# Moving the pair-sum and low-part work of the projection's last chunk from GPSIMD to VectorE

A Trainium2 kernel in raw Bass, reviewed for correctness before it was run.

## The reference

~~~python
import numpy as np
import jax
import jax.numpy as jnp
def _softmax(x, axis=-1):
    return jax.nn.softmax(x, axis=axis)
def _gelu(x):
    return jax.nn.gelu(x, approximate=True)
def _silu(x):
    return jax.nn.silu(x)
def _sigmoid(x):
    return jax.nn.sigmoid(x)
def _layernorm(x, axis=-1, eps=1e-05):
    m = jnp.mean(x, axis=axis, keepdims=True)
    v = jnp.var(x, axis=axis, keepdims=True)
    return (x - m) / jnp.sqrt(v + eps)
def _scatter_add(tgt, idx, src, axis=0):
    return tgt.at[idx].add(src)
def _segment_sum(src, seg, n):
    return jax.ops.segment_sum(src, seg, n)
kernel_name = 'mk_macaron_d1_jaxref_r8_68ff08'
def setup_inputs(seed: int=0):
    np.random.seed(seed)
    _w = jnp.asarray
    def _L0_attn_setup():
        import jax, jax.numpy as jnp
        import numpy as np
        D_MODEL = 128
        N_HEADS = 16
        D_K = D_MODEL // N_HEADS
        THETA = 10000.0
        def _rope(x, pos):
            half = D_K // 2
            inv_freq = THETA ** (-jnp.arange(0, half, dtype=jnp.float32) * 2.0 / D_K)
            ang = pos[:, None].astype(jnp.float32) * inv_freq[None, :]
            cos, sin = (jnp.cos(ang), jnp.sin(ang))
            x1, x2 = (x[..., 0::2], x[..., 1::2])
            r1 = x1 * cos - x2 * sin
            r2 = x1 * sin + x2 * cos
            out = jnp.stack([r1, r2], axis=-1).reshape(x.shape)
            return out
        key = jax.random.key(seed)
        ks = jax.random.split(key, 5)
        b, s = (4, 256)
        sc = 1.0 / np.sqrt(D_MODEL)
        return {'x': jax.random.normal(ks[0], (b, s, D_MODEL), dtype=jnp.float32), 'Wq': jax.random.normal(ks[1], (D_MODEL, D_MODEL), dtype=jnp.float32) * sc, 'Wk': jax.random.normal(ks[2], (D_MODEL, D_MODEL), dtype=jnp.float32) * sc, 'Wv': jax.random.normal(ks[3], (D_MODEL, D_MODEL), dtype=jnp.float32) * sc, 'Wo': jax.random.normal(ks[4], (D_MODEL, D_MODEL), dtype=jnp.float32) * sc}
    _L0_attn_in = _L0_attn_setup()
    def _L0_ffn_setup():
        import jax, jax.numpy as jnp
        import numpy as np
        B, S, D, F, E = (4, 256, 128, 512, 8)
        LN_EPS = 1e-05
        key = jax.random.key(seed)
        ks = jax.random.split(key, 6)
        sc = 0.02
        return {'x': jax.random.normal(ks[0], (B, S, D), dtype=jnp.float32), 'Wr': jax.random.normal(ks[1], (D, E), dtype=jnp.float32) * sc, 'br': jnp.zeros((E,), jnp.float32), 'ln_g': jnp.ones((D,), jnp.float32), 'ln_b': jnp.zeros((D,), jnp.float32), 'W1': jax.random.normal(ks[2], (E, D, F), dtype=jnp.float32) * sc, 'b1': jnp.zeros((E, F), jnp.float32), 'W2': jax.random.normal(ks[3], (E, F, D), dtype=jnp.float32) * sc, 'b2': jnp.zeros((E, D), jnp.float32)}
    _L0_ffn_in = _L0_ffn_setup()
    _d = {'L0_attn_x': _L0_attn_in['x'], 'L0_attn_Wq': _L0_attn_in['Wq'], 'L0_attn_Wk': _L0_attn_in['Wk'], 'L0_attn_Wv': _L0_attn_in['Wv'], 'L0_attn_Wo': _L0_attn_in['Wo'], 'L0_ffn_Wr': _L0_ffn_in['Wr'], 'L0_ffn_br': _L0_ffn_in['br'], 'L0_ffn_ln_g': _L0_ffn_in['ln_g'], 'L0_ffn_ln_b': _L0_ffn_in['ln_b'], 'L0_ffn_W1': _L0_ffn_in['W1'], 'L0_ffn_b1': _L0_ffn_in['b1'], 'L0_ffn_W2': _L0_ffn_in['W2'], 'L0_ffn_b2': _L0_ffn_in['b2']}
    _x0 = _d['L0_attn_x']
    _d['L0_attn_x'] = jax.random.normal(jax.random.fold_in(jax.random.key(seed), 1), (4, 1024, 128), dtype=_x0.dtype)
    del _x0
    return _d
def reference(L0_attn_x, L0_attn_Wq, L0_attn_Wk, L0_attn_Wv, L0_attn_Wo, L0_ffn_Wr, L0_ffn_br, L0_ffn_ln_g, L0_ffn_ln_b, L0_ffn_W1, L0_ffn_b1, L0_ffn_W2, L0_ffn_b2):
    def _L0_attn_ref(x, Wq, Wk, Wv, Wo):
        import jax, jax.numpy as jnp
        import numpy as np
        D_MODEL = 128
        N_HEADS = 16
        D_K = D_MODEL // N_HEADS
        THETA = 10000.0
        def _rope(x, pos):
            half = D_K // 2
            inv_freq = THETA ** (-jnp.arange(0, half, dtype=jnp.float32) * 2.0 / D_K)
            ang = pos[:, None].astype(jnp.float32) * inv_freq[None, :]
            cos, sin = (jnp.cos(ang), jnp.sin(ang))
            x1, x2 = (x[..., 0::2], x[..., 1::2])
            r1 = x1 * cos - x2 * sin
            r2 = x1 * sin + x2 * cos
            out = jnp.stack([r1, r2], axis=-1).reshape(x.shape)
            return out
        b, s, _ = x.shape
        pos = jnp.arange(s)
        def split_heads(t):
            return t.reshape(b, s, N_HEADS, D_K).transpose(0, 2, 1, 3).reshape(b * N_HEADS, s, D_K)
        q = split_heads(x @ Wq.T)
        k = split_heads(x @ Wk.T)
        v = split_heads(x @ Wv.T)
        q = _rope(q, pos)
        k = _rope(k, pos)
        score = jnp.einsum('bqd,bkd->bqk', q, k)
        causal = jnp.tril(jnp.ones((s, s), dtype=bool))
        score = jnp.where(causal[None], score, -jnp.inf)
        attn = jax.nn.softmax(score / jnp.sqrt(jnp.float32(D_K)), axis=-1)
        out = jnp.einsum('bqk,bkd->bqd', attn, v)
        out = out.reshape(b, N_HEADS, s, D_K).transpose(0, 2, 1, 3).reshape(b, s, D_MODEL)
        return out @ Wo.T
    def _L0_ffn_ref(x, Wr, br, ln_g, ln_b, W1, b1, W2, b2):
        import jax, jax.numpy as jnp
        import numpy as np
        B, S, D, F, E = (4, 256, 128, 512, 8)
        LN_EPS = 1e-05
        tokens_shape = x.shape[:-1]
        xt = x.reshape(-1, x.shape[-1])
        router_logits = xt @ Wr + br
        router_probs = jax.nn.softmax(router_logits, axis=-1)
        gates = jnp.max(router_probs, axis=-1, keepdims=True)
        idx = jnp.argmax(router_probs, axis=-1)
        onehot = jax.nn.one_hot(idx, E, dtype=xt.dtype)
        mu = jnp.mean(xt, axis=-1, keepdims=True)
        var = jnp.mean(jnp.square(xt - mu), axis=-1, keepdims=True)
        xn = (xt - mu) * jax.lax.rsqrt(var + LN_EPS) * ln_g + ln_b
        h = jnp.einsum('te,td,edf->tf', onehot, xn, W1) + b1[idx]
        h = jax.nn.relu(h)
        y = jnp.einsum('te,tf,efd->td', onehot, h, W2) + b2[idx]
        y = y * gates
        return y.reshape(tokens_shape + (y.shape[-1],))
    x = L0_attn_x
    x = x + 0.5 * _L0_ffn_ref(_layernorm(x, axis=-1), L0_ffn_Wr, L0_ffn_br, L0_ffn_ln_g, L0_ffn_ln_b, L0_ffn_W1, L0_ffn_b1, L0_ffn_W2, L0_ffn_b2)
    x = x + _L0_attn_ref(_layernorm(x, axis=-1), L0_attn_Wq, L0_attn_Wk, L0_attn_Wv, L0_attn_Wo)
    x = x + 0.5 * _L0_ffn_ref(_layernorm(x, axis=-1), L0_ffn_Wr, L0_ffn_br, L0_ffn_ln_g, L0_ffn_ln_b, L0_ffn_W1, L0_ffn_b1, L0_ffn_W2, L0_ffn_b2)
    return x
_drawn_inputs = setup_inputs
def setup_inputs(seed=0):
    import zlib
    import numpy as np
    out = dict(_drawn_inputs(seed))
    spreads = {'L0_ffn_br': (0.0, 0.381),
     'L0_ffn_ln_g': (1.0, 0.6),
     'L0_ffn_ln_b': (0.0, 0.8),
     'L0_ffn_b1': (0.0, 0.8),
     'L0_ffn_b2': (0.0, 0.452)}
    factors = {'L0_ffn_Wr': 2.753, 'L0_ffn_W1': 4.869, 'L0_ffn_W2': 3.81}
    for name, (base, spread) in spreads.items():
        noise = np.random.default_rng([zlib.crc32(name.encode()), seed]).standard_normal(out[name].shape)
        drawn = base * np.exp(spread * noise) if base else spread * noise
        out[name] = jnp.asarray(drawn.astype(out[name].dtype))
    for name, factor in factors.items():
        out[name] = (out[name] * factor).astype(out[name].dtype)
    return out
~~~

## The kernel before

This version passed the check below.

Parts that the change does not touch are left out, as marked.

~~~python
from contextlib import ExitStack, contextmanager
import numpy as np
import concourse.bass as bass
from concourse import mybir
F32 = mybir.dt.float32
BF16 = mybir.dt.bfloat16
U32 = mybir.dt.uint32
I32 = mybir.dt.int32
ALU = mybir.AluOpType
ACT = mybir.ActivationFunctionType
AX = mybir.AxisListType
B, S, D = 4, 1024, 128
H, DK = 16, 8
E, F = 8, 512
P = 128
NT = B * S // P
TB = S // P
FB = F // P
NS = NT + E
EPS = 1e-5
SCALE = DK ** -0.5
NEG = -1e30
QH = 4
NST = B * H // QH
RW = QH * DK
KINDS = 3
PR = KINDS * KINDS * DK
MR = KINDS
CH = 512
NCH = S // CH
CB = CH // P
TW = 2 * D + 1
HALF_GATE = 2 * D
W1W, W2W = F + FB, FB * D + D
LR = 8
WARM = 18
GATHER_AHEAD = 4
RING = 3
CONST = {}
# ... lines 40 to 44 left out
CONST_W = _at
# ... lines 46 to 69 left out
@contextmanager
def steps(eng, start, end, step):
    with eng.Fori(start // step, end // step) as i:
        yield i * step
def wait(eng, sem, value):
    if isinstance(value, int) and value <= 0:
        return
    eng.wait_ge(sem, value)
class Chain:
    def __init__(self, eng, sem):
        self.eng, self.sem, self.n = eng, sem, 0
    def __call__(self, ins):
        self.n += 1
        ins.then_inc(self.sem, 1)
        self.eng.wait_ge(self.sem, self.n)
class Kept:
    pass
def build(nc, x, Wp, Wr, br, ln, Wb1, W2, b2, const, out):
    ctx = ExitStack()
    with ctx:
        def sb(name, shape, dt=F32):
            return ctx.enter_context(nc.sbuf_tensor(name, shape, dt))
# ... lines 92 to 116 left out
        n.q_dram = nc.dram_tensor("q_split", (KINDS * DK, NCH, B * H, CH), BF16, kind="Internal").ap()
        n.k_dram = nc.dram_tensor("k_split", (KINDS * DK, B * H, S), BF16, kind="Internal").ap()
        n.rows_dram = [nc.dram_tensor(f"rows{r}", (B * S, TW), F32, kind="Internal").ap() for r in range(2)]
        n.x_dram = nc.dram_tensor("x_after_first", (B * S, D), F32, kind="Internal").ap()
        def sem(name):
            return ctx.enter_context(nc.semaphore(name))
# ... lines 123 to 132 left out
HEAD_W = CONST["cos"][0]
def setup(nc, n):
    with ExitStack() as ctx:
        block = ctx.enter_context(nc.Block())
        def load_x(eng, b):
            eng.dma_start(n.tok[:, b * TB:(b + 1) * TB, 0:D],
                          n.x[b].rearrange("(n p) d -> p n d", p=P)).then_inc(n.x_loaded[b], 16)
        @block.sync
# ... lines 141 to 159 left out
LOADS = 5
def first_block_pool(nc, pool, n):
    pool.wait_ge(n.table_loaded, 16)
    link = Chain(pool, n.ring_init)
    link(nc.gpsimd.tensor_copy(n.maskb[:, :], n.c("mask")))
    for r in range(RING):
        link(nc.gpsimd.memset(n.ks[r][64:PR + MR, :], 1.0))
        link(nc.gpsimd.memset(n.vs[r][:, :, :, DK + 1:], 0.0))
        link(nc.gpsimd.memset(n.vs[r][:, :, :, DK:DK + 1], 1.0))
def warm_up(nc, pe, n, ps, times):
    with pe.Fori(0, times) as _:
        for k in range(4):
            nc.tensor.matmul(ps[:, :], n.onesb[:, :], n.onesb[:, :], start=True, stop=True)
def token_stats(nc, dve, n, stat_done, link, ready):
# ... lines 174 to 179 left out
    even, odd, sq_even, sq_odd = (n.stats[:, :, k] for k in (1, 4, 2, 5))
    link(nc.vector.tensor_tensor(mean, even, odd, ALU.add))
    link(nc.vector.tensor_scalar(mean, mean, 0.5, None, ALU.mult))
    link(nc.vector.tensor_tensor(var, sq_even, sq_odd, ALU.add))
    link(nc.vector.tensor_tensor(even, even, odd, ALU.subtract))
    link(nc.vector.scalar_tensor_tensor(even, even, 0.25, even, ALU.mult, ALU.mult))
    link(nc.vector.scalar_tensor_tensor(var, var, 1.0 / D, even, ALU.mult, ALU.add))
def rsqrt(nc, dve, link, out, var, shifted, root, corr, square_ready, root_ready, turn):
    nc.vector.tensor_scalar(shifted[:, :], var, EPS, None, ALU.add).then_inc(square_ready, 1)
    dve.wait_ge(root_ready, turn)
    link(nc.vector.reciprocal(out[:, :], root[:, :]))
    link(nc.vector.tensor_tensor(corr[:, :], out[:, :], out[:, :], ALU.mult))
    link(nc.vector.tensor_tensor(corr[:, :], corr[:, :], shifted[:, :], ALU.mult))
    link(nc.vector.tensor_scalar(corr[:, :], corr[:, :], -0.5, 1.5, ALU.mult, ALU.add))
    link(nc.vector.tensor_tensor(out[:, :], out[:, :], corr[:, :], ALU.mult))
def root_of(nc, act, root, shifted, square_ready, root_ready, turn):
    act.wait_ge(square_ready, turn)
    nc.scalar.activation(root[:, :], shifted[:, :], ACT.Sqrt).then_inc(root_ready, 1)
def ffn(nc, n, r, target):
    NCHK = NT // 4
    outer = ExitStack()
    with outer:
        def sb(name, shape, dt=F32):
            return outer.enter_context(nc.sbuf_tensor(f"f{r}_{name}", shape, dt))
# ... lines 204 to 215 left out
        with ExitStack() as ctx:
            def sem(name):
                return ctx.enter_context(nc.semaphore(f"f{r}_{name}"))
            psT = [ctx.enter_context(nc.psum_tensor(f"f{r}_psT{i}", [P, 512], F32)) for i in range(2)]
            psL = ctx.enter_context(nc.psum_tensor(f"f{r}_psL", [P, NT, E], F32))
            psR = ctx.enter_context(nc.psum_tensor(f"f{r}_psR", [P, NT, E], F32))
            psC = ctx.enter_context(nc.psum_tensor(f"f{r}_psC", [P, E], F32))
            psW = ctx.enter_context(nc.psum_tensor(f"f{r}_psW", [P, P], F32))
            slot_is = ctx.enter_context(nc.sbuf_tensor(f"f{r}_slot_is", [P, NT, P], BF16))
            tile_is, tile_lo, tile_hi = (ctx.enter_context(nc.sbuf_tensor(f"f{r}_{k}", [P, NT, NS], BF16))
                                         for k in ("tile_is", "tile_lo", "tile_hi"))
            place = [ctx.enter_context(nc.sbuf_tensor(f"f{r}_place{i}", [P, NT], U32)) for i in range(2)]
            numf = [ctx.enter_context(nc.sbuf_tensor(f"f{r}_numf{i}", [P, NS], F32)) for i in range(2)]
            psN = [ctx.enter_context(nc.psum_tensor(f"f{r}_psN{i}", [P, NS], F32)) for i in range(2)]
# ... lines 230 to 240 left out
            def _(dve):
# ... lines 242 to 250 left out
                for t in range(NT):
                    nc.vector.tensor_scalar(n.shared[:, t, :], n.tok[:, t, 0:D], n.mean[:, t:t + 1],
                                            scale[:, t:t + 1],
                                            ALU.subtract, ALU.mult).then_inc(normed, 1)
                logit, other, rank = lg
                dve.wait_ge(logits_done, NT)
# ... lines 257 to 260 left out
                link(nc.vector.tensor_tensor(logit[:, :, :], logit[:, :, :],
                                             n.brb[:, :].unsqueeze(1).to_broadcast([P, NT, E]), ALU.add))
                top, pick = small[4], small[5]
                link(nc.vector.reduce_max(top[:, :], logit[:, :, :], AX.X))
# ... lines 265 to 269 left out
                nc.vector.tensor_tensor(onehot[:, :, :], pick[:, :].unsqueeze(2).to_broadcast([P, NT, E]),
                                        rampb, ALU.is_equal).then_inc(onehot_ready, 1)
                nc.vector.tensor_tensor(logit[:, :, :], logit[:, :, :], topb, ALU.subtract).then_inc(shifted, 1)
                dve.wait_ge(exp_done, 1)
                link(nc.vector.reduce_sum(top[:, :], logit[:, :, :], AX.X))
# ... lines 275 to 286 left out
                link(nc.vector.scalar_tensor_tensor(rank[:, :, :],
                                                    first[:, :].unsqueeze(1).to_broadcast([P, NT, E]), float(P),
                                                    psR[:, :, :], ALU.mult, ALU.add))
                link(nc.vector.tensor_tensor(rank[:, :, :], rank[:, :, :], onehot[:, :, :], ALU.mult))
                link(nc.vector.reduce_sum(pick[:, :], rank[:, :, :], AX.X))
# ... lines 292 to 294 left out
                link(nc.vector.tensor_copy(slot[:, :], place[1][:, :]))
                link(nc.vector.tensor_tensor(tile_start[:, :], pick[:, :], slot[:, :], ALU.subtract))
                link(nc.vector.tensor_scalar(tile_start[:, :], tile_start[:, :], 1.0 / P, None, ALU.mult))
                link(nc.vector.tensor_tensor(tile_is[:, :, :], tile_start[:, :].unsqueeze(2).to_broadcast([P, NT, NS]),
# ... lines 299 to 302 left out
                for q in range(0, NT, TB):
                    nc.vector.tensor_tensor(slot_is[:, q:q + TB, :],
                                            slot[:, q:q + TB].unsqueeze(2).to_broadcast([P, TB, P]),
                                            n.c("slot").unsqueeze(1).to_broadcast([P, TB, P]),
                                            ALU.is_equal).then_inc(slots_found, 1)
                link(nc.vector.tensor_tensor(first[:, :], first[:, :], ntile[:, :], ALU.add))
                link(nc.vector.tensor_tensor(te[:, :, :], first[0:1, :].unsqueeze(1).to_broadcast([1, NS, E]),
                                             n.c("tile", 1).unsqueeze(2).to_broadcast([1, NS, E]), ALU.is_le))
# ... lines 311 to 313 left out
                dve.wait_ge(numbers_done, 1)
                link(nc.vector.tensor_scalar(numf[0][:, :], psN[1][:, :], float(P), float(B * S), ALU.mult, ALU.add))
                link(nc.vector.tensor_tensor(numf[0][:, :], numf[0][:, :], psN[0][:, :], ALU.add))
                link(nc.vector.tensor_scalar(numf[1][:, :], numf[0][:, :], float(B * S - 1), None, ALU.min))
                nc.vector.tensor_copy(number[:, :], numf[0][:, :])
# ... lines 319 to 386 left out
            if r == 0:
                @block.gpsimd
                def _(pool):
                    first_block_pool(nc, pool, n)
        with ExitStack() as ctx:
            def sem(name):
                return ctx.enter_context(nc.semaphore(f"g{r}_{name}"))
            def psum(name, width):
                return ctx.enter_context(nc.psum_tensor(f"g{r}_{name}", [P, width], F32))
            def ring(name, count, width):
                return [ctx.enter_context(nc.sbuf_tensor(f"g{r}_{name}{i}", [P, width], F32)) for i in range(count)]
# ... lines 398 to 408 left out
            block = ctx.enter_context(nc.Block())
            def run(eng, step):
                for t in range(-GATHER_AHEAD, LR):
                    step(t, t % LR)
                with steps(eng, LR, NS - LR, LR) as t:
                    for k in range(LR):
                        step(t + k, k)
                for t in range(NS - LR, NS + 3):
                    step(t, t % LR)
            def there(t):
                return not isinstance(t, int) or 0 <= t < NS
            def expert_of(eng, t):
                return eng.value_load(tile_expert[0:1, ds(t, 1)], min_val=0, max_val=E - 1)
            @block.tensor
            def _(pe):
# ... lines 424 to 475 left out
            def _(dve):
# ... lines 477 to 480 left out
                        nc.vector.tensor_copy(w1s[k % 4][:, :], n.w1[:, ds(e, 1), :]).then_inc(w1_ready, 1)
                def bias_hidden(t, k):
                    if there(t):
                        dve.wait_ge(h_done, t + 1)
                        wait(dve, h_ready, t - 1)
                        nc.vector.tensor_tensor(
                            hid[k % 2][:, :].rearrange("p (f t) -> p f t", f=FB),
                            psH[k % 2][:, :].rearrange("p (f t) -> p f t", f=FB),
                            w1s[k % 4][:, F:].unsqueeze(2).to_broadcast([P, FB, P]), ALU.add).then_inc(h_biased, 1)
                def weigh(t, k):
                    if there(t):
                        dve.wait_ge(y_done, t + 1)
                        nc.vector.tensor_tensor(yb[k % 2][:, :], psY[k % 2][:, :], w2s[k % 4][:, FB * D:],
                                                ALU.add).then_inc(y_biased, 1)
                def add_x(t, k):
                    if there(t):
                        if not (isinstance(t, int) and t < 4):
                            before = (k - 4) % LR
                            dve.wait_ge(y_stored[before], (t - 4 - before) * (16 // LR) + 16)
                        dve.wait_ge(y_biased, t + 1)
                        nc.vector.scalar_tensor_tensor(ys[k % 4][:, :], yb[k % 2][:, :], row[k][:, HALF_GATE:HALF_GATE + 1],
                                                       row[k][:, 0:D], ALU.mult, ALU.add).then_inc(y_ready, 1)
                def step(t, k):
                    bias_hidden(t, k)
                    weigh(t - 1, (k - 1) % LR)
                    first_weights(t + 2, (k + 2) % LR)
                    add_x(t - 1, (k - 1) % LR)
                run(dve, step)
            @block.gpsimd
            def _(pool):
                def gather(t, k):
                    if there(t):
                        wait(pool, y_stored[k], (t - k) * (16 // LR))
                        pool.indirect_dma_start(
                            out=row[k][:, :], out_offset=None, in_=n.rows_dram[r][:, :],
                            in_offset=bass.IndirectOffsetOnAxis(ap=there_number[:, t:t + 1],
                                                                axis=0)).then_inc(loaded[k], 16)
                def back(t, k):
                    if there(t):
                        pool.wait_ge(y_ready, t + 1)
                        pool.indirect_dma_start(
                            out=target, out_offset=bass.IndirectOffsetOnAxis(
                                ap=number[:, t:t + 1], axis=0),
                            in_=ys[k % 4][:, :], in_offset=None, bounds_check=B * S - 1,
                            oob_is_err=False).then_inc(y_stored[k], 16)
                def step(t, k):
                    gather(t + GATHER_AHEAD, (k + GATHER_AHEAD) % LR)
                    back(t - 1, (k - 1) % LR)
                for t in range(-GATHER_AHEAD, NS + 1):
                    step(t, t % LR)
                for k in range(LR):
                    pool.wait_ge(y_stored[k], 16 * (NS // LR))
STACK_DMAS = 1 + KINDS * NCH
def load_stacks(sp, n, s, q, k, loaded):
    sp.dma_start(k[0:PR, :], n.k_dram[:, ds(s * QH, QH), :].rearrange("d h t -> d (h t)")
                 .unsqueeze(0).to_broadcast([KINDS, KINDS * DK, QH * S])).then_inc(loaded, 16)
    for ch in range(NCH):
        for kind in range(KINDS):
            sp.dma_start(q[kind * KINDS * DK:(kind + 1) * KINDS * DK, ch * QH * CH:(ch + 1) * QH * CH],
                         n.q_dram[kind * DK:(kind + 1) * DK, ch, ds(s * QH, QH), :]
                         .rearrange("d h t -> d (h t)").unsqueeze(0)
                         .to_broadcast([KINDS, DK, QH * CH])).then_inc(loaded, 16)
def project(nc, n):
    NC8 = B * NCH
    QB = H // QH
    with ExitStack() as ctx:
        def sb(name, shape, dt=F32):
            return ctx.enter_context(nc.sbuf_tensor(f"p_{name}", shape, dt))
        def psum(name):
            return ctx.enter_context(nc.psum_tensor(f"p_{name}", [P, CH], F32))
        def sem(name):
            return ctx.enter_context(nc.semaphore(f"p_{name}"))
        small = [sb(f"small{i}", [P, NT]) for i in range(3)]
        an = [sb(f"an{i}", [P, CB, D]) for i in range(2)]
        anT = [sb(f"anT{i}", [P, CH]) for i in range(2)]
        rot = [[sb(f"rot{i}{k}", [P, CH]) for k in range(2)] for i in range(2)]
        tmp = [[sb(f"tmp{i}{k}", [P, CH]) for k in range(2)] for i in range(2)]
        rest = [[sb(f"rest{i}{k}", [P, CH]) for k in range(2)] for i in range(2)]
        part = [[[sb(f"part{i}{k}{m}", [P, CH], BF16) for m in range(KINDS)] for k in range(2)] for i in range(2)]
        psA, psV = psum("psA"), psum("psV")
        psP = [[psum(f"psP{i}{k}") for k in range(2)] for i in range(2)]
        stat_done, chain, square_ready, root_ready, normed, turned, turned_copied, v_done, v_copied = (
            sem(k) for k in ("stat_done", "chain", "square_ready", "root_ready", "normed", "turned",
                             "turned_copied", "v_done", "v_copied"))
        proj_done, rotated, summed, hi_done, rest_done, mid_done, lo_done = (
            [sem(f"{k}{i}") for i in range(2)] for k in (
                "proj_done", "rotated", "summed", "hi_done", "rest_done", "mid_done", "lo_done"))
        x_back = [sem(f"x_back{b}") for b in range(B)]
        split_stored = [[sem(f"split_stored{i}{k}") for k in range(2)] for i in range(2)]
        block = ctx.enter_context(nc.Block())
        @block.vector
        def _(dve):
            link = Chain(dve, chain)
            token_stats(nc, dve, n, stat_done, link, x_back)
            rsqrt(nc, dve, link, n.rstd, n.var[:, :], *small, square_ready, root_ready, 1)
            def normalise(g, k):
                wait(dve, turned, g - 1)
                for j in range(CB):
                    last = nc.vector.tensor_scalar(an[k][:, j, :], n.tok[:, ds(g * CB + j, 1), 0:D],
                                                   n.mean[:, ds(g * CB + j, 1)], n.rstd[:, ds(g * CB + j, 1)],
                                                   ALU.subtract, ALU.mult)
                last.then_inc(normed, 1)
            def rotate(g, k):
                for i in range(2):
                    dve.wait_ge(proj_done[i], g + 1)
                    wait(dve, rest_done[i], g - 1)
                    nc.vector.tensor_tensor(rot[i][k][:, :], psP[i][0][:, :], n.c("cos")[:, k * CH:(k + 1) * CH],
                                            ALU.mult)
                    nc.vector.tensor_tensor(tmp[i][k][:, :], psP[i][1][:, :], n.c("sin")[:, k * CH:(k + 1) * CH],
                                            ALU.mult).then_inc(rotated[i], 1)
            def subtract_hi(g, k):
                for i in range(2):
                    dve.wait_ge(hi_done[i], g + 1)
                    wait(dve, lo_done[i], g - 1)
                    nc.vector.tensor_tensor(rest[i][k][:, :], rot[i][k][:, :], part[i][k][0][:, :],
                                            ALU.subtract).then_inc(rest_done[i], 1)
            normalise(0, 0)
            normalise(1, 1)
            normalise(2, 0)
            rotate(0, 0)
            normalise(3, 1)
            rotate(1, 1)
            subtract_hi(0, 0)
            with steps(dve, 2, NC8 - 2, 2) as g:
                normalise(g + 2, 0)
                rotate(g, 0)
                subtract_hi(g - 1, 1)
                normalise(g + 3, 1)
                rotate(g + 1, 1)
                subtract_hi(g, 0)
            rotate(NC8 - 2, 0)
            subtract_hi(NC8 - 3, 1)
            rotate(NC8 - 1, 1)
            subtract_hi(NC8 - 2, 0)
            subtract_hi(NC8 - 1, 1)
        @block.tensor
        def _(pe):
            def turn(g, k):
                pe.wait_ge(normed, g + 1)
                wait(pe, turned_copied, g)
                for j in range(CB):
                    last = nc.tensor.transpose(psA[:, j * P:(j + 1) * P], an[k][:, j, :], n.c("ident"))
                last.then_inc(turned, 1)
            def products(g, k):
                pe.wait_ge(turned_copied, g + 1)
                for i in range(2):
                    wait(pe, rotated[i], g)
                    for m in range(2):
                        last = nc.tensor.matmul(psP[i][m][:, :], n.wproj[:, 2 * i + m, :], anT[k][:, :],
                                                start=True, stop=True)
                    last.then_inc(proj_done[i], 1)
                wait(pe, v_copied, g)
                for j in range(CB):
                    last = nc.tensor.matmul(psV[:, j * P:(j + 1) * P], anT[k][:, j * P:(j + 1) * P],
                                            n.wproj[:, 4, :], start=True, stop=True)
                last.then_inc(v_done, 1)
            turn(0, 0)
            turn(1, 1)
            products(0, 0)
            with steps(pe, 0, NC8 - 2, 2) as g:
                turn(g + 2, 0)
                products(g + 1, 1)
                turn(g + 3, 1)
                products(g + 2, 0)
            products(NC8 - 1, 1)
        @block.scalar
        def _(act):
            root_of(nc, act, small[1], small[0], square_ready, root_ready, 1)
            def copy_turned(g, k):
                act.wait_ge(turned, g + 1)
                wait(act, v_done, g - 1)
                nc.scalar.activation(anT[k][:, :], psA[:, :], ACT.Copy).then_inc(turned_copied, 1)
            def values(g, k):
                act.wait_ge(v_done, g + 1)
                nc.scalar.activation(n.vals[:, ds((g - k) * 2, QB), k * CB:(k + 1) * CB, :],
                                     psV[:, :].rearrange("p (j q r) -> p q j r", j=CB, q=QB),
                                     ACT.Copy).then_inc(v_copied, 1)
            def hi(g, k):
                for i in range(2):
                    act.wait_ge(summed[i], g + 1)
                    wait(act, split_stored[i][k], 16 * KINDS // 2 * (g - k))
                    nc.scalar.activation(part[i][k][0][:, :], rot[i][k][:, :], ACT.Copy).then_inc(hi_done[i], 1)
            def mid(g, k):
                for i in range(2):
                    act.wait_ge(rest_done[i], g + 1)
                    nc.scalar.activation(part[i][k][1][:, :], rest[i][k][:, :], ACT.Copy).then_inc(mid_done[i], 1)
            copy_turned(0, 0)
            copy_turned(1, 1)
            values(0, 0)
            copy_turned(2, 0)
            hi(0, 0)
            values(1, 1)
            copy_turned(3, 1)
            mid(0, 0)
            hi(1, 1)
            with steps(act, 2, NC8 - 2, 2) as g:
                values(g, 0)
                copy_turned(g + 2, 0)
                mid(g - 1, 1)
                hi(g, 0)
                values(g + 1, 1)
                copy_turned(g + 3, 1)
                mid(g, 0)
                hi(g + 1, 1)
            values(NC8 - 2, 0)
            mid(NC8 - 3, 1)
            hi(NC8 - 2, 0)
            values(NC8 - 1, 1)
            mid(NC8 - 2, 0)
            hi(NC8 - 1, 1)
            mid(NC8 - 1, 1)
        @block.gpsimd
        def _(pool):
            def add_pairs(g, k):
                for i in range(2):
                    pool.wait_ge(rotated[i], g + 1)
                    nc.gpsimd.tensor_tensor(rot[i][k][:, :], rot[i][k][:, :], tmp[i][k][:, :],
                                            ALU.add).then_inc(summed[i], 1)
            def subtract_mid(g, k):
                for i in range(2):
                    pool.wait_ge(mid_done[i], g + 1)
                    nc.gpsimd.tensor_tensor(part[i][k][2][:, :], rest[i][k][:, :], part[i][k][1][:, :],
                                            ALU.subtract).then_inc(lo_done[i], 1)
            add_pairs(0, 0)
            add_pairs(1, 1)
            with steps(pool, 2, NC8, 2) as g:
                for k in range(2):
                    subtract_mid(g - 2 + k, k)
                    add_pairs(g + k, k)
            subtract_mid(NC8 - 2, 0)
            subtract_mid(NC8 - 1, 1)
        @block.sync
        def _(sp):
            for b in range(B):
                sp.dma_start(n.tok[:, b * TB:(b + 1) * TB, 0:D],
                             n.x_dram[b * S:(b + 1) * S, :].rearrange("(n p) d -> p n d", p=P)).then_inc(x_back[b], 16)
            def keep(g):
                for k in range(2):
                    for i in range(2):
                        sp.wait_ge(lo_done[i], g + k + 1)
                        for m in range(KINDS):
                            rows = slice(m * DK, (m + 1) * DK)
                            if i == 0:
                                there = n.q_dram[rows, k, ds(g * (H // 2), H), :]
                            else:
                                there = n.k_dram[rows, ds(g * (H // 2), H), k * CH:(k + 1) * CH]
                            sp.dma_start(there.rearrange("d h t -> h d t"),
                                         part[i][k][m][:, :]).then_inc(split_stored[i][k], 16)
            with steps(sp, 0, NC8, 2) as g:
                keep(g)
            load_stacks(sp, n, 0, n.qs[0], n.ks[0], n.first_stack_loaded)
            for i in range(2):
                for k in range(2):
                    sp.wait_ge(split_stored[i][k], 16 * KINDS * NC8 // 2)
def attention(nc, n):
    units = []
    for ch in range(NCH):
        for j in range((ch + 1) * CB):
            q0 = max(j * P, ch * CH)
            units.append((ch, j, q0, (ch + 1) * CH - q0))
    UN = len(units)
    SC = UN * QH
    diagonal = [u for u, (ch, j, q0, w) in enumerate(units) if j * P == q0]
    half_start = [0, CB]
    half_end = [CB, UN]
    tiles = [((h, h + 1), i) for i in range(CB) for h in range(0, QH, 2)]
    HALF_TILES = len(tiles)
    tiles += [((h,), i) for i in range(CB, TB) for h in range(QH)]
    MT = len(tiles)
    tile_cost = [len(heads) * (i + 1) * P + 120 for heads, i in tiles]
    tile_total = sum(tile_cost)
    att_total = sum(2 * w * QH for _, _, _, w in units)
    def plan(first, last):
        found, att, tile = [], 0, 0
        def spread():
            nonlocal tile
            while not last and tile < MT and sum(tile_cost[:tile + 1]) * att_total <= att * tile_total + AHEAD:
                found.append(("tile", tile, 0))
                tile += 1
        for u in range(UN):
            w = units[u][3]
            for h in range(QH):
                found.append(("score", u, h))
                att += w
                if h == 1:
                    if u >= LAG:
                        found.append(("weigh", u - LAG, 0))
                        att += QH * units[u - LAG][3]
                    elif not first:
                        found.append(("weigh", u - LAG, 1))
                        att += QH * units[u - LAG + UN][3]
                spread()
            for at, what, arg, there in EXTRAS:
                if at == u and (there or not (first if arg == 1 and what == "turn_out" else last)):
                    found.append((what, arg, 0))
        att = att_total * 2
        spread()
        return found
    def uses(first, last):
        return [(0, what, arg) for what, arg, _ in plan(first, last) if what in ("tile", "turn_max", "turn_out")]
    LAG = 2
    AHEAD = tile_total * tile_cost[0] // 2
    EXTRAS = [(1, "turn_max", 1, True), (3, "turn_out", 1, False), (7, "turn_out", 0, True),
              (8, "turn_max", 0, False)]
    before_loop = [(0, "tile", t) for t in range(MT // 2)] + [(0, "turn_max", 0)]
    before_loop += [(0, "tile", t) for t in range(MT // 2, MT)]
    USES = len(uses(False, False))
    def base(s, first):
        return len(before_loop) if first else len(before_loop) + len(uses(True, False)) + (s - 1) * USES
    PARITY = base(1, False) % 2
    assert USES % 2 == 0
    def q_col(h, q):
        return (q // CH * QH + h) * CH + q % CH
    with ExitStack() as ctx:
        def sb(name, shape, dt=F32):
            return ctx.enter_context(nc.sbuf_tensor(f"a_{name}", shape, dt))
        def psum(name, width):
            return ctx.enter_context(nc.psum_tensor(f"a_{name}", [P, width], F32))
        def sem(name):
            return ctx.enter_context(nc.semaphore(f"a_{name}"))
        qs = n.qs + [sb(f"qs{i}", [PR + MR, QH * S], BF16) for i in range(1, RING)]
        ks, vs = n.ks, n.vs
        MP = KINDS * QH * CB
# ... lines 804 to 816 left out
        QB = H // QH
# ... lines 818 to 823 left out
        block = ctx.enter_context(nc.Block())
        def run(eng, stage):
            stage(0, 0, 0, True, False)
            with eng.Fori(0, (NST - 4) // RING) as i:
                for k in range(1, RING + 1):
                    stage(i * RING + k, k % RING, i + k // RING, False, False)
# ... lines 830 to 955 left out
        def _(dve):
# ... lines 957 to 1002 left out
            normalise(NST - 1, 1, end, psS[end % 2])
        @block.gpsimd
        def _(pool):
            half_ready = {}
            for what, found in (("first", uses(True, False)), ("middle", uses(False, False))):
                for half, t in ((0, HALF_TILES - 1), (1, MT - 1)):
                    half_ready[what, half] = [k for k, (_, w, a) in enumerate(found) if (w, a) == ("tile", t)][0] + 1
            def split(s, half, count, order):
                pool.wait_ge(use_read, count)
                wait(pool, maxT_ready, 2 * s + half)
                src = rowmax[:, :, half * CB:(half + 1) * CB]
                done = order * 4
                def link(ins, k):
                    ins.then_inc(split_chain, 1)
                    pool.wait_ge(split_chain, done + k)
                zero = zeros[:, :, :]
                link(nc.gpsimd.tensor_tensor(maxpart[:, 0, :, :], zero, src, ALU.subtract), 1)
                link(nc.gpsimd.tensor_tensor(maxrest[0][:, :, :], src, maxpart[:, 0, :, :], ALU.add), 2)
                link(nc.gpsimd.tensor_tensor(maxpart[:, 1, :, :], zero, maxrest[0][:, :, :], ALU.subtract), 3)
                link(nc.gpsimd.tensor_tensor(maxrest[1][:, :, :], maxrest[0][:, :, :], maxpart[:, 1, :, :],
                                             ALU.add), 4)
                nc.gpsimd.tensor_tensor(maxpart[:, 2, :, :], zero, maxrest[1][:, :, :],
                                        ALU.subtract).then_inc(split_done, 1)
            def values(s, r):
                wait(pool, pv_done, (s - RING + 1) * UN + 1)
                nc.gpsimd.tensor_copy(vs[r][:, :, :, 0:DK],
                                      n.vals[:, ds(s, 1), :, :].rearrange("p s j (h d) -> p (s j) h d", h=QH)
                                      ).then_inc(v_ready, 1)
            def mask(s, u):
                pool.wait_ge(exp_done, s * SC + (u + 1) * QH)
                part = prob[:, u % RING, :, 0:P]
                nc.gpsimd.tensor_tensor(gate[:, u:u + 1], zeros[0:1, 0, 0:1], zeros[0:1, 0, 1:2], ALU.add)
                nc.gpsimd.affine_select(out=part, in_=part, compare_op=ALU.is_ge, fill=0.0, base=0,
                                        pattern=[[0, QH], [1, P]], channel_multiplier=-1).then_inc(masked, 1)
            def stage(s, r, turn, first, last):
# ... lines 1038 to 1044 left out
                if not last:
                    split(s + 1, 1, base(s, first) + half_ready["first" if first else "middle", 1], 2 * s + 3)
            pool.wait_ge(cleared, 1)
            nc.gpsimd.tensor_copy(vs[0][:, :, :, 0:DK],
                                  n.vals[:, 0, :, :].rearrange("p j (h d) -> p j h d", h=QH)).then_inc(v_ready, 1)
            split(0, 0, HALF_TILES, 0)
            split(0, 1, len(before_loop), 1)
            run(pool, stage)
def output_projection(nc, n):
    QB = H // QH
    G = NT // CB
    with ExitStack() as ctx:
        oT = [ctx.enter_context(nc.sbuf_tensor(f"o_T{i}", [P, CH], F32)) for i in range(2)]
        psT = [ctx.enter_context(nc.psum_tensor(f"o_psT{i}", [P, CH], F32)) for i in range(2)]
        psY = [ctx.enter_context(nc.psum_tensor(f"o_psY{i}", [P, CH], F32)) for i in range(2)]
        turned, turned_copied, projected, added = (ctx.enter_context(nc.semaphore(f"o_{k}")) for k in (
# ... lines 1061 to 1087 left out
        def _(dve):
            for g in range(G):
                dve.wait_ge(projected, g + 1)
                part = n.tok[:, g * CB:(g + 1) * CB, 0:D]
                nc.vector.tensor_tensor(part, part, psY[g % 2][:, :].rearrange("p (j d) -> p j d", j=CB),
                                        ALU.add).then_inc(added, 1)
_OUT = (B, S, D)
def kernel(**inputs):
    import concourse.bacc as bacc
    from concourse.bass_utils import run_bass_kernel_spmd
    def arr(name):
# ... lines 1099 to 1113 left out
    args = {k: nc.dram_tensor(f"in_{k}", a.shape, mybir.dt.from_np(a.dtype), kind="ExternalInput").ap()
            for k, a in arrays.items()}
    out = nc.dram_tensor("out_x", _OUT, F32, kind="ExternalOutput").ap()
# ... lines 1117 to 1120 left out
~~~

## The change

In `project`, GPSIMD adds the rotated pairs and forms the third bf16 part for all eight chunks, and its last steps trail behind the other engines. The change lifts `add_pairs` and `subtract_mid` to helpers that take an engine, and gives those steps for the final chunk `NC8 - 1` to VectorE, which is free by then and faster at two-input elementwise work. The GPSIMD loop is shortened by one trip and its last chunks are written out by hand. All semaphores and their totals stay as they were, so ScalarE and SyncE are unchanged.

~~~diff
--- before.py
+++ after.py
@@ -567,8 +567,18 @@
                 "proj_done", "rotated", "summed", "hi_done", "rest_done", "mid_done", "lo_done"))
         x_back = [sem(f"x_back{b}") for b in range(B)]
         split_stored = [[sem(f"split_stored{i}{k}") for k in range(2)] for i in range(2)]
         block = ctx.enter_context(nc.Block())
+        def add_pairs(ops, eng, g, k):
+            for i in range(2):
+                eng.wait_ge(rotated[i], g + 1)
+                ops.tensor_tensor(rot[i][k][:, :], rot[i][k][:, :], tmp[i][k][:, :],
+                                        ALU.add).then_inc(summed[i], 1)
+        def subtract_mid(ops, eng, g, k):
+            for i in range(2):
+                eng.wait_ge(mid_done[i], g + 1)
+                ops.tensor_tensor(part[i][k][2][:, :], rest[i][k][:, :], part[i][k][1][:, :],
+                                        ALU.subtract).then_inc(lo_done[i], 1)
         @block.vector
         def _(dve):
             link = Chain(dve, chain)
             token_stats(nc, dve, n, stat_done, link, x_back)
@@ -610,10 +620,12 @@
                 subtract_hi(g, 0)
             rotate(NC8 - 2, 0)
             subtract_hi(NC8 - 3, 1)
             rotate(NC8 - 1, 1)
+            add_pairs(nc.vector, dve, NC8 - 1, 1)
             subtract_hi(NC8 - 2, 0)
             subtract_hi(NC8 - 1, 1)
+            subtract_mid(nc.vector, dve, NC8 - 1, 1)
         @block.tensor
         def _(pe):
             def turn(g, k):
                 pe.wait_ge(normed, g + 1)
@@ -690,26 +702,18 @@
             hi(NC8 - 1, 1)
             mid(NC8 - 1, 1)
         @block.gpsimd
         def _(pool):
-            def add_pairs(g, k):
-                for i in range(2):
-                    pool.wait_ge(rotated[i], g + 1)
-                    nc.gpsimd.tensor_tensor(rot[i][k][:, :], rot[i][k][:, :], tmp[i][k][:, :],
-                                            ALU.add).then_inc(summed[i], 1)
-            def subtract_mid(g, k):
-                for i in range(2):
-                    pool.wait_ge(mid_done[i], g + 1)
-                    nc.gpsimd.tensor_tensor(part[i][k][2][:, :], rest[i][k][:, :], part[i][k][1][:, :],
-                                            ALU.subtract).then_inc(lo_done[i], 1)
-            add_pairs(0, 0)
-            add_pairs(1, 1)
-            with steps(pool, 2, NC8, 2) as g:
+            add_pairs(nc.gpsimd, pool, 0, 0)
+            add_pairs(nc.gpsimd, pool, 1, 1)
+            with steps(pool, 2, NC8 - 2, 2) as g:
                 for k in range(2):
-                    subtract_mid(g - 2 + k, k)
-                    add_pairs(g + k, k)
-            subtract_mid(NC8 - 2, 0)
-            subtract_mid(NC8 - 1, 1)
+                    subtract_mid(nc.gpsimd, pool, g - 2 + k, k)
+                    add_pairs(nc.gpsimd, pool, g + k, k)
+            subtract_mid(nc.gpsimd, pool, NC8 - 4, 0)
+            add_pairs(nc.gpsimd, pool, NC8 - 2, 0)
+            subtract_mid(nc.gpsimd, pool, NC8 - 3, 1)
+            subtract_mid(nc.gpsimd, pool, NC8 - 2, 0)
         @block.sync
         def _(sp):
             for b in range(B):
                 sp.dma_start(n.tok[:, b * TB:(b + 1) * TB, 0:D],
~~~

## The check

The check is the build for the chip, then a run in the instruction-level simulator with its race detector on. The run must end, and the outputs must be finite and agree with the reference within bounds. The ways it can end:

A. it passes
B. a data race: two accesses to the same memory (SBUF, PSUM or DRAM) that nothing orders, a PSUM bank conflict among them
C. a semaphore race: a wait that different increments can meet, or an increment or clear that is not ordered with a wait and can change what the wait sees
D. deadlock or hang: instructions wait on each other for ever, whether the build finds the cycle, the simulator stops, or the run times out
E. NaN or inf turns up in an output or on the way
F. wrong values: finite, but they differ from the reference by more than the check allows
G. a read of memory that was never written or still holds another tile's data, or an access out of bounds
H. the build refuses the kernel: no space, an operand or instruction that the hardware rules do not allow, or a check of the builder such as low-precision accumulation
I. the chip stops the program with an error

## The review, before the run

The constants are `NCH = 2` and `NC8 = 8`, with chunk g using buffer k = g % 2.

**Totals.** The pool runs `add_pairs` for 0 and 1. Its loop `steps(pool, 2, NC8 - 2, 2)` makes two trips (g = 2, 4) covering 2 to 5, and chunk 6 is written out. VectorE adds chunk 7, so `summed[i]` reaches 8. `subtract_mid` runs on the pool for 0 to 6 and on VectorE for 7, so `lo_done[i]` reaches 8. No chunk is missed or done twice.

**Who increments `summed[i]` (least trusted).** It used to have one producer, so the n-th increment always meant chunk n-1. Now the 7th is meant to be the pool's `add_pairs(nc.gpsimd, pool, NC8 - 2, 0)` and the 8th VectorE's `add_pairs(nc.vector, dve, NC8 - 1, 1)`. ScalarE's `hi(6, 0)` runs `act.wait_ge(summed[i], g + 1)`, which is a wait for 7.

What VectorE has waited for before its increment:
- `rotated[i] >= 8` and `rest_done[i] >= 6`, both its own increments.
- `proj_done[i] >= 8` from TensorE. `products(7, 1)` depends on `turned_copied >= 8` and `rotated[i] >= 7`, neither of which involves pool chunk 6.
- `hi_done[i] >= 6` and `lo_done[i] >= 4`, from `subtract_hi(5, 1)`. These prove the pool finished add 5 and `subtract_mid` 3.

None of these follows the pool's add 6. The first wait that would prove it is `hi_done[i] >= 7` in `subtract_hi(NC8 - 2, 0)`, which stands after the new `add_pairs` line.

With `summed[i]` at 6, either engine's increment can therefore make it 7. If VectorE's comes first, `hi(6, 0)` copies `rot[i][0]` while the pool has yet to add `tmp[i][0]` in place. The usual timing probably favours the pool, since VectorE still has two `subtract_hi` and four rotate instructions to run. That is not an order.

**`lo_done[i]` has the same shape.** SyncE's `keep(6)` with k = 0 waits for 7, meant for the pool's `subtract_mid` 6. VectorE's `subtract_mid` 7 waits for `mid_done[i] >= 8`. That proves ScalarE finished mid 6 and mid 7, but not that the pool consumed mid 6. VectorE's increment could release the DMA of `part[i][0][2]` early. The final wait for 8 is unambiguous, but the wait for 7 is not.

**Earlier waits.** `summed >= 6` is safe, because VectorE's increment follows its own `hi_done >= 6` wait. `lo_done >= 6` in `subtract_hi(7, 1)` is safe, because VectorE's `lo_done` increment comes later in its program.

**Buffers of chunk 7.**
- `rot[i][1]` and `tmp[i][1]`: VectorE writes them and waits `rotated[i] >= 8` before the in-place add, so the same-engine read after write is covered. The older readers are closed by `rest_done >= 6`.
- `rest[i][1]`: `mid_done >= 8` follows `rest_done >= 8`, so the write precedes `subtract_mid`. The pool's read for chunk 5 is closed by `lo_done >= 6`.
- `part[i][1][2]`: `hi(7, 1)` waits `split_stored[i][1] >= 24 * 6 = 144`, which is all nine DMAs of chunks 1, 3 and 5. VectorE writes after that through `mid_done >= 8`.

**Deadlock.** `add_pairs` 7 needs only VectorE's own rotate. `hi(7)` needs `mid(6)`, which needs `subtract_hi(6)`. `mid(7)` needs `subtract_hi(7)`, and `subtract_mid` 7 follows. No cycle was found.

**Operands and numerics.** All operands are [128, 512] in SBUF starting at partition 0, so the VectorE rule on inputs in different quadrants is not touched. fp32 minus bf16 into bf16 is an elementwise VectorE operation with no accumulation. The arithmetic is unchanged, no new buffer is read unwritten, and no space is added.

The semaphores now have two unordered producers, with intermediate waits that either can satisfy. A race detector should object to this even when the simulated timing gives the right values.

Chances: A 0.10, B 0.07, C 0.78, D 0.01, E 0.01, F 0.01, G 0.01, H 0.01, I 0.00.

Forecast: C

## The result

The version failed with a semaphore race.

~~~text
SemaphoreRace: DVE (I-2990) increments semaphore 167:p_summed0 from 7 to 8 and is not ordered after Activation (I-3196)'s wait for it >= 7, which can be met by Pool (I-3263) (incremented it to 7) and also by this update: on hardware the wait may pass after either.
~~~

## The repair

A later version passed the same check. Against the failing version:

~~~diff
--- before.py
+++ after.py
@@ -559,31 +559,32 @@
         part = [[[sb(f"part{i}{k}{m}", [P, CH], BF16) for m in range(KINDS)] for k in range(2)] for i in range(2)]
         psA, psV = psum("psA"), psum("psV")
         psP = [[psum(f"psP{i}{k}") for k in range(2)] for i in range(2)]
         stat_done, chain, square_ready, root_ready, normed, turned, turned_copied, v_done, v_copied = (
             sem(k) for k in ("stat_done", "chain", "square_ready", "root_ready", "normed", "turned",
                              "turned_copied", "v_done", "v_copied"))
         proj_done, rotated, summed, hi_done, rest_done, mid_done, lo_done = (
             [sem(f"{k}{i}") for i in range(2)] for k in (
                 "proj_done", "rotated", "summed", "hi_done", "rest_done", "mid_done", "lo_done"))
+        last_summed, last_lo_done = ([sem(f"{k}{i}") for i in range(2)] for k in ("last_summed", "last_lo_done"))
         x_back = [sem(f"x_back{b}") for b in range(B)]
         split_stored = [[sem(f"split_stored{i}{k}") for k in range(2)] for i in range(2)]
         block = ctx.enter_context(nc.Block())
-        def add_pairs(ops, eng, g, k):
+        def add_pairs(ops, eng, g, k, done=summed):
             for i in range(2):
                 eng.wait_ge(rotated[i], g + 1)
                 ops.tensor_tensor(rot[i][k][:, :], rot[i][k][:, :], tmp[i][k][:, :],
-                                        ALU.add).then_inc(summed[i], 1)
-        def subtract_mid(ops, eng, g, k):
+                                        ALU.add).then_inc(done[i], 1)
+        def subtract_mid(ops, eng, g, k, done=lo_done):
             for i in range(2):
                 eng.wait_ge(mid_done[i], g + 1)
                 ops.tensor_tensor(part[i][k][2][:, :], rest[i][k][:, :], part[i][k][1][:, :],
-                                        ALU.subtract).then_inc(lo_done[i], 1)
+                                        ALU.subtract).then_inc(done[i], 1)
         @block.vector
         def _(dve):
             link = Chain(dve, chain)
             token_stats(nc, dve, n, stat_done, link, x_back)
             rsqrt(nc, dve, link, n.rstd, n.var[:, :], *small, square_ready, root_ready, 1)
             def normalise(g, k):
                 wait(dve, turned, g - 1)
                 for j in range(CB):
                     last = nc.vector.tensor_scalar(an[k][:, j, :], n.tok[:, ds(g * CB + j, 1), 0:D],
@@ -615,22 +616,22 @@
                 normalise(g + 2, 0)
                 rotate(g, 0)
                 subtract_hi(g - 1, 1)
                 normalise(g + 3, 1)
                 rotate(g + 1, 1)
                 subtract_hi(g, 0)
             rotate(NC8 - 2, 0)
             subtract_hi(NC8 - 3, 1)
             rotate(NC8 - 1, 1)
-            add_pairs(nc.vector, dve, NC8 - 1, 1)
+            add_pairs(nc.vector, dve, NC8 - 1, 1, last_summed)
             subtract_hi(NC8 - 2, 0)
             subtract_hi(NC8 - 1, 1)
-            subtract_mid(nc.vector, dve, NC8 - 1, 1)
+            subtract_mid(nc.vector, dve, NC8 - 1, 1, last_lo_done)
         @block.tensor
         def _(pe):
             def turn(g, k):
                 pe.wait_ge(normed, g + 1)
                 wait(pe, turned_copied, g)
                 for j in range(CB):
                     last = nc.tensor.transpose(psA[:, j * P:(j + 1) * P], an[k][:, j, :], n.c("ident"))
                 last.then_inc(turned, 1)
             def products(g, k):
@@ -663,19 +664,22 @@
                 wait(act, v_done, g - 1)
                 nc.scalar.activation(anT[k][:, :], psA[:, :], ACT.Copy).then_inc(turned_copied, 1)
             def values(g, k):
                 act.wait_ge(v_done, g + 1)
                 nc.scalar.activation(n.vals[:, ds((g - k) * 2, QB), k * CB:(k + 1) * CB, :],
                                      psV[:, :].rearrange("p (j q r) -> p q j r", j=CB, q=QB),
                                      ACT.Copy).then_inc(v_copied, 1)
             def hi(g, k):
                 for i in range(2):
-                    act.wait_ge(summed[i], g + 1)
+                    if isinstance(g, int) and g == NC8 - 1:
+                        act.wait_ge(last_summed[i], 1)
+                    else:
+                        act.wait_ge(summed[i], g + 1)
                     wait(act, split_stored[i][k], 16 * KINDS // 2 * (g - k))
                     nc.scalar.activation(part[i][k][0][:, :], rot[i][k][:, :], ACT.Copy).then_inc(hi_done[i], 1)
             def mid(g, k):
                 for i in range(2):
                     act.wait_ge(rest_done[i], g + 1)
                     nc.scalar.activation(part[i][k][1][:, :], rest[i][k][:, :], ACT.Copy).then_inc(mid_done[i], 1)
             copy_turned(0, 0)
             copy_turned(1, 1)
             values(0, 0)
@@ -715,29 +719,33 @@
             subtract_mid(nc.gpsimd, pool, NC8 - 2, 0)
         @block.sync
         def _(sp):
             for b in range(B):
                 sp.dma_start(n.tok[:, b * TB:(b + 1) * TB, 0:D],
                              n.x_dram[b * S:(b + 1) * S, :].rearrange("(n p) d -> p n d", p=P)).then_inc(x_back[b], 16)
             def keep(g):
                 for k in range(2):
                     for i in range(2):
-                        sp.wait_ge(lo_done[i], g + k + 1)
+                        if isinstance(g, int) and g + k == NC8 - 1:
+                            sp.wait_ge(last_lo_done[i], 1)
+                        else:
+                            sp.wait_ge(lo_done[i], g + k + 1)
                         for m in range(KINDS):
                             rows = slice(m * DK, (m + 1) * DK)
                             if i == 0:
                                 there = n.q_dram[rows, k, ds(g * (H // 2), H), :]
                             else:
                                 there = n.k_dram[rows, ds(g * (H // 2), H), k * CH:(k + 1) * CH]
                             sp.dma_start(there.rearrange("d h t -> h d t"),
                                          part[i][k][m][:, :]).then_inc(split_stored[i][k], 16)
-            with steps(sp, 0, NC8, 2) as g:
+            with steps(sp, 0, NC8 - 2, 2) as g:
                 keep(g)
+            keep(NC8 - 2)
             load_stacks(sp, n, 0, n.qs[0], n.ks[0], n.first_stack_loaded)
             for i in range(2):
                 for k in range(2):
                     sp.wait_ge(split_stored[i][k], 16 * KINDS * NC8 // 2)
 def attention(nc, n):
     units = []
     for ch in range(NCH):
         for j in range((ch + 1) * CB):
             q0 = max(j * P, ch * CH)
~~~

## Which parts matter

Each of these was run through the same check:

- only the part of the repair at lines 568 to 568 (from `x_back = [sem(f"x_back{b}") for b in range(B)]`) of the failing version: failed with a semaphore race, as before
- only the part of the repair at lines 571 to 571 (from `def add_pairs(ops, eng, g, k):`) of the failing version: failed with a semaphore race, as before
- the repair without its part at lines 624 to 627 (from `add_pairs(nc.vector, dve, NC8 - 1, 1)`) of the failing version: failed with a semaphore race, as before
- the repair without its part at lines 672 to 672 (from `act.wait_ge(summed[i], g + 1)`) of the failing version: deadlocked ("DeadlockException: Deadlock detected! / simulate(): machine quiescent with 5 timeline(s) still parked — deadlock: /   core 0 I-3000: parked on SemWait { wait: SyncWait { sync_type: semaphore, id: 169, ant_name: Some("p_hi_done0"), wait_mode: sem_ge_imm, wait_value: Some(8), wait_reg: None }, receive_overhead_ns: 11 }")
- the repair without its part at lines 724 to 735 (from `sp.wait_ge(lo_done[i], g + k + 1)`) of the failing version: deadlocked ("DeadlockException: Deadlock detected! / simulate(): machine quiescent with 5 timeline(s) still parked — deadlock: /   core 0 I-11663: parked on SemWait { wait: SyncWait { sync_type: semaphore, id: 175, ant_name: Some("p_lo_done0"), wait_mode: sem_ge_reg, wait_value: None, wait_reg: Some("SP_tmp_3323") }, receive_overhead_ns: 0 }")

## Why

**The fault.** In the failing version `summed[i]` has two producers whose last increments nothing orders. `NC8` is 8. GPSIMD performs `add_pairs` for chunks 0 and 1, two loop trips (g = 2 and 4) cover chunks 2 to 5, and `add_pairs(nc.gpsimd, pool, NC8 - 2, 0)` handles chunk 6. That is seven increments per `summed[i]`. VectorE makes the eighth with `add_pairs(nc.vector, dve, NC8 - 1, 1)`.

ScalarE's `hi(NC8 - 2, 0)` runs `act.wait_ge(summed[i], g + 1)`, a wait for 7. It is meant to prove that GPSIMD summed chunk 6. Once the count is 6, either engine's next increment makes it 7.

VectorE does not wait for GPSIMD's seventh increment first. Before its own, it has `hi_done[i] >= 6` and `lo_done[i] >= 4` from `subtract_hi(NC8 - 3, 1)`, then `proj_done[i] >= 8` and `rest_done[i] >= 6` from `rotate(NC8 - 1, 1)`. None of these follows GPSIMD's chunk-6 add. The wait that would, `hi_done[i] >= 7` in `subtract_hi(NC8 - 2, 0)`, stands one line below.

In the simulated run GPSIMD came first, and VectorE took the count "from 7 to 8". The detector still reported that the wait for 7 "can be met by Pool (I-3263) (incremented it to 7) and also by this update".

**The repair.** VectorE's chunk-7 steps now increment `last_summed` and `last_lo_done`. Each `summed[i]` and `lo_done[i]` then has GPSIMD as its only producer, in program order, and stops at 7. The n-th increment again names chunk n - 1. This cures the fault, because the ambiguous count no longer exists.

The parts show what carries it:
- Declaring the semaphores alone, or adding the `done` parameter to the helper alone, leaves the race. In both, VectorE's calls still increment the shared semaphore.
- The repair without the changed VectorE calls fails with the race as before, so the repair needs the increments moved.
- Without the change in `hi`, the run deadlocks. On ScalarE, `hi(NC8 - 1, 1)` comes before `mid(NC8 - 1, 1)` and waits for `summed[i] >= 8`, which can now reach only 7. On VectorE, `subtract_hi(NC8 - 1, 1)` comes after `add_pairs` and waits for `hi_done[i] >= 8`, the wait named in the message. VectorE waits for ScalarE, which waits for an increment that has moved elsewhere.
- Without the change in `keep`, the last trip's k = 1 step on SyncE waits for `lo_done[i]` at 8, by the code. GPSIMD stops at 7, and the parked wait is on `p_lo_done0`.

The last `keep` is written out after the loop because the test `isinstance(g, int)` can pick the other semaphore only when `g` is a Python integer. The last calls of `hi` already had integers.

**Not settled.** The tool named only `p_summed0`. By the code `lo_done` has the same defect: VectorE's `subtract_mid` for chunk 7 waits for `mid_done[i] >= 8`, which does not prove that GPSIMD ran `subtract_mid(nc.gpsimd, pool, NC8 - 2, 0)`. A repair of `summed` alone was not run. Moving VectorE's `add_pairs` below `subtract_hi(NC8 - 2, 0)` would order the `summed` increment after the wait for 7. That is also not run, and it would leave `lo_done` to be solved separately.

## On a chip

It could do harm: if VectorE's increment landed first, `hi` for chunk 6 could copy `rot[i][0]` before or during GPSIMD's in-place add. This rests on the code, on the tool's remark that "on hardware the wait may pass after either", and on the Trainium skill's architecture overview, which says that engines run in parallel and synchronize only through semaphores. No run shows that order occurring or wrong values coming from it.

## The review in hindsight

The review was right, in letter and in cause. The deciding step was to ask what a count now means: "Now the 7th is meant to be the pool's" add and "the 8th VectorE's". It then listed VectorE's latest waits on `rotated`, `rest_done`, `proj_done`, `hi_done` and `lo_done` before its increment and concluded that "None of these follows the pool's add 6."

It also named the line that would have closed the gap, `hi_done[i] >= 7` in `subtract_hi(NC8 - 2, 0)`, and saw that this line stands after the new call. It did not let correct totals or likely timing count as an order. The tool's message names the same semaphore, the same wait for 7 and the same two engines.

The similar finding on `lo_done` agrees with the code and with the repair, but no run reported it separately. No real flaw was found.

## What to carry to other kernels

When part of a loop's work moves to another engine, check every wait on the counting semaphores it increments, including the intermediate values. A correct final total does not show which engine supplied the n-th increment.
Give the moved work its own semaphore, or show that, for every wait for a lower count, the second producer increments only after the increments that wait is meant to count or after the wait has passed. When increments move, move every wait that counted them too: both runs that left an old wait in place deadlocked.
